# A change to a kernel

A Trainium2 kernel in raw Bass for eight cores. Each change is traced through the code before it is run; then its result is given, and at the end why.

## The inputs

From the reference program:

~~~python
kernel_name = 'mk_dlrm_tower_d1_rec_r8_9814b5'
~~~

The reference program's inputs, by name, type and shape, before any split over the cores:

~~~text
dense_ctx: float32 [2048, 16]
ids: int32 [2048, 40]
tbl_0: float32 [12500, 32]
tbl_1: float32 [1250, 32]
tbl_2: float32 [1000, 32]
tbl_3: float32 [12500, 32]
tbl_4: float32 [125000, 32]
tbl_5: float32 [125000, 32]
tbl_6: float32 [1000, 32]
tbl_7: float32 [125000, 32]
tbl_8: float32 [1250, 32]
tbl_9: float32 [1000, 32]
tbl_10: float32 [12500, 32]
tbl_11: float32 [1250, 32]
tbl_12: float32 [125000, 32]
tbl_13: float32 [12500, 32]
tbl_14: float32 [1250, 32]
tbl_15: float32 [1000, 32]
tbl_16: float32 [12500, 32]
tbl_17: float32 [12500, 32]
tbl_18: float32 [125000, 32]
tbl_19: float32 [12500, 32]
tbl_20: float32 [125000, 32]
tbl_21: float32 [1000, 32]
tbl_22: float32 [1000, 32]
tbl_23: float32 [1000, 32]
tbl_24: float32 [12500, 32]
tbl_25: float32 [12500, 32]
tbl_26: float32 [12500, 32]
tbl_27: float32 [1250, 32]
tbl_28: float32 [1000, 32]
tbl_29: float32 [1000, 32]
tbl_30: float32 [1000, 32]
tbl_31: float32 [12500, 32]
tbl_32: float32 [1000, 32]
tbl_33: float32 [1250, 32]
tbl_34: float32 [12500, 32]
tbl_35: float32 [1000, 32]
tbl_36: float32 [1000, 32]
tbl_37: float32 [1250, 32]
tbl_38: float32 [1000, 32]
tbl_39: float32 [12500, 32]
W_top1: float32 [796, 512]
b_top1: float32 [512]
W_top2: float32 [512, 256]
b_top2: float32 [256]
W_top3: float32 [256, 1]
L0_rec_W: float32 [780, 32, 32]
~~~

## The kernel

This version passes the check below.

~~~python
from contextlib import ExitStack
import numpy as np
import concourse.bass as bass
from concourse import mybir
from concourse.alu_op_type import AluOpType as ALU
F32 = mybir.dt.float32
I32 = mybir.dt.int32
ACT = mybir.ActivationFunctionType
CORES = 8
P = 128
FIELDS = 40
DIM = 32
PER = P // DIM
GROUPS = FIELDS // PER
BATCH = 2048
ROWS = BATCH // CORES
BT = ROWS // P
DENSE = 16
H1, H2 = 512, 256
M1, M2 = H1 // P, H2 // P
SMALL = (2, 6, 9, 15, 21, 22, 23, 28, 29, 30, 32, 35)
HOT = len(SMALL)
HOT_ROWS, LOW, LOW_BITS = 1000, 8, 3
HIGH = HOT_ROWS // LOW
HALVES = LOW * DIM // P
HOT_GROUPS = HOT // PER
KIND = "HHGHGGGGGG"
HOT_AT = [n for n in range(GROUPS) if KIND[n] == "H"]
COLD_AT = [n for n in range(GROUPS) if KIND[n] == "G"]
COLD = tuple(f for f in range(FIELDS) if f not in SMALL)
ORDER = [0] * FIELDS
for _i, _n in enumerate(HOT_AT):
    ORDER[PER * _n:PER * (_n + 1)] = SMALL[PER * _i:PER * (_i + 1)]
for _i, _n in enumerate(COLD_AT):
    ORDER[PER * _n:PER * (_n + 1)] = COLD[PER * _i:PER * (_i + 1)]
DIAGONAL = (((0, (1, 2)), (2, (3,)), (3, (0,))), ((1, (2, 3)),))
TILES = 4
def all_units():
    halves = [(n, h) for n in range(GROUPS) for h in range(n)]
    at = [[] for _ in range(GROUPS)]
    waiting = []
    for n in range(GROUPS):
        waiting += [(m, h) for m, h in halves if m == n]
        while len(waiting) > 1:
            two = sorted((waiting.pop(0), waiting.pop(0)), key=lambda x: x[1])
            at[n] += [("quad", two, 0), ("quad", two, 1)]
        if n % 2:
            at[n].append(("diagonal", n - 1))
    for half in waiting:
        at[GROUPS - 1].append(("half", half))
    return at
UNITS_AT = all_units()
UNIT_LIST = [u for us in UNITS_AT for u in us]
UNITS = len(UNIT_LIST)
TWO_BLOCKS = 2 * P // (TILES * PER)
LAST = UNITS // TWO_BLOCKS * TWO_BLOCKS
ZBLOCKS = 2 * (UNITS // TWO_BLOCKS) + 1
ZDENSE = (UNITS - LAST) * PER
SELS = P // (4 * PER)
assert UNITS - LAST == 2
def z_place(u, j):
    if u >= LAST:
        return ZBLOCKS - 1, DIM * j + PER * (u - LAST)
    r = u % TWO_BLOCKS
    return 2 * (u // TWO_BLOCKS) + j % 2, DIM * (2 * (r % 2) + j // 2) + PER * (r // 2)
FIRST_COL = []
_cols = 0
for _u in UNIT_LIST:
    if _u[0] == "quad":
        FIRST_COL.append(_cols if _u[2] == 0 else FIRST_COL[-1])
        _cols += 2 * P if _u[2] == 1 else 0
    else:
        FIRST_COL.append(_cols)
        _cols += TILES * P
W_COLS = _cols
PIECES = 5
def end_col(u):
    return FIRST_COL[u] + (2 if UNIT_LIST[u][0] == "quad" else TILES) * P
def tile_pairs(u):
    unit, out = UNIT_LIST[u], []
    for j in range(TILES):
        i, k = divmod(j, 2)
        if unit[0] == "quad":
            n, h = unit[1][k]
            q = 2 * unit[2] + i
            out.append((FIRST_COL[u] + P * k, [(q, PER * n + q, h, range(PER))]))
        elif unit[0] == "half":
            n, h = unit[1]
            out.append((FIRST_COL[u] + P * j, [(j, PER * n + j, h, range(PER))]))
        else:
            n = unit[1] + i
            out.append((FIRST_COL[u] + P * j, [(q, PER * n + q, n, places) for q, places in DIAGONAL[k]]))
    return out
def last_group(u):
    unit = UNIT_LIST[u]
    if unit[0] == "quad":
        return max(n for n, _ in unit[1])
    return unit[1][0] if unit[0] == "half" else unit[1] + 1
PIECE_ENDS = []
for _p in range(PIECES):
    _want = W_COLS * (_p + 1) // PIECES
    PIECE_ENDS.append(min((end_col(u) for u in range(UNITS) if end_col(u) >= _want), default=W_COLS))
PIECE_ENDS[-1] = W_COLS
PIECE_OF = [min(p for p in range(PIECES) if PIECE_ENDS[p] >= end_col(u)) for u in range(UNITS)]
T_RING = 3
PROD_RING = 6
WARM = 8
LATE = (2, 3)
def steps():
    order = [("warm",), ("one_hot", 0), ("one_hot", 1)]
    slots = []
    products = []
    waiting = []
    layer1 = []
    def slot(*what):
        slots.append(what)
        if what[0] in ("hot", "unit"):
            products.append(what)
        return len(slots) - 1
    def drain_two():
        u = waiting.pop(0)
        waiting.pop(0)
        order.append(("drain_units", u))
        if (u + 2) % TWO_BLOCKS == 0 or u + 2 == UNITS:
            blocks = sorted({z_place(u, j)[0] for j in range(TILES)})
            order.append(("zout", blocks))
            layer1.extend([("rest",)] + [("layer1", k, m) for k in blocks for m in range(M1) if m not in LATE])
    def piece_of_layer1():
        if layer1:
            order.append(layer1.pop(0))
    unit = 0
    for n in range(GROUPS):
        if KIND[n] == "H":
            g = HOT_AT.index(n)
            for half in range(HALVES):
                order.append(("fill_hot", slot("hot", g, half)))
            s = slot("turn", n)
            for half in range(HALVES):
                order.append(("drain_hot", s, g, half))
            order.append(("out", s, n))
            if g + 2 < HOT_GROUPS:
                order.append(("one_hot", g + 2))
        else:
            s = slot("turn", n)
            order += [("turn", s, n), ("out", s, n)]
        if n + 1 < GROUPS and KIND[n + 1] == "H" and n < 1:
            continue
        ready = [u for m in range(n + 1) for u in range(UNITS) if u >= unit and UNIT_LIST[u] in UNITS_AT[m]]
        while ready:
            if UNIT_LIST[ready[0]][0] == "quad":
                two = [ready.pop(0), ready.pop(0)]
                order.append(("fill_two", [slot("unit", u) for u in two], two))
            else:
                two = [ready.pop(0)]
                order.append(("fill_one", slot("unit", two[0]), two[0]))
            unit += len(two)
            while len(waiting) > 1:
                drain_two()
            piece_of_layer1()
            piece_of_layer1()
            waiting.extend(two)
    while len(waiting) > 1:
        drain_two()
    order += [x for x in layer1 if x != ("rest",)]
    late = slot("layer1")
    before_last = next(i for i, x in enumerate(order) if x == ("zout", [ZBLOCKS - 1])) - 1
    order[before_last:before_last] = [("late_layer1", late, k, m) for k in range(ZBLOCKS - 1) for m in LATE]
    order += [("late_layer1", late, ZBLOCKS - 1, m) for m in LATE]
    order.append(("layers23", slot("layer2"), slot("layer3")))
    return order, slots, products
ORDERED, SLOTS, PRODUCTS = steps()
PRODUCT_OF = {what: i for i, what in enumerate(PRODUCTS)}
PRODUCT_SLOT = [SLOTS.index(what) for what in PRODUCTS]
DRAINS = [x for x in ORDERED if x[0] in ("drain_hot", "drain_units")]
DRAIN_OF = {}
for _i, _x in enumerate(DRAINS):
    if _x[0] == "drain_hot":
        DRAIN_OF[PRODUCT_OF["hot", _x[2], _x[3]]] = _i
    else:
        DRAIN_OF[PRODUCT_OF["unit", _x[1]]] = DRAIN_OF[PRODUCT_OF["unit", _x[1] + 1]] = _i
DRAIN_OF_UNITS = {x[1]: i for i, x in enumerate(DRAINS) if x[0] == "drain_units"}
DRAIN_NUMBER = {x[1:]: i for i, x in enumerate(DRAINS)}
ZOUTS = [x[1] for x in ORDERED if x[0] == "zout"]
ZOUT_OF = {k: i for i, ks in enumerate(ZOUTS) for k in ks}
assert [x[2] for x in ORDERED if x[0] == "out"] == list(range(GROUPS))
assert [x for x in ORDERED if x[0] in ("drain_hot", "drain_units")] == DRAINS
def tower(nc, ids, hot_ids, consts, hot_tables, dense_t, place, tables, weights, w1, w2, out):
    with ExitStack() as ctx:
        def sb(name, shape, dt=F32):
            return ctx.enter_context(nc.sbuf_tensor(name, shape, dt))
        def ps(name, shape):
            return ctx.enter_context(nc.psum_tensor(name, shape, F32))
        def sem(name):
            return ctx.enter_context(nc.semaphore(name))
        idx = sb("idx", [P, BT, FIELDS], I32)
        hot_idx = sb("hot_idx", [P, HOT_GROUPS, PER * ROWS], I32)
        low = sb("low", [P, HOT_GROUPS, PER * ROWS], I32)
        high = sb("high", [P, 2, PER * ROWS], I32)
        one_hots = sb("one_hots", [P, 2, PER, ROWS])
        consts_sb = sb("consts_sb", [P, CONSTS])
        table = sb("table", [P, HOT, LOW * DIM])
        gathered = sb("gathered", [P, len(COLD_AT), BT, P])
        emb = sb("emb", [P, GROUPS, ROWS])
        w_sb = sb("w_sb", [P, W_COLS])
        prod = sb("prod", [P, PROD_RING, TILES, ROWS])
        z = sb("z", [P, ZBLOCKS, ROWS])
        dense = sb("dense", [DENSE, ROWS])
        place_sb = sb("place_sb", [DENSE, DIM])
        w1_sb = sb("w1_sb", [P, ZBLOCKS, H1])
        w2_sb = sb("w2_sb", [P, M1, H2])
        h1 = sb("h1", [P, M1, ROWS])
        h2 = sb("h2", [P, M2, ROWS])
        y = sb("y_sb", [1, ROWS])
        blank = sb("blank", [P, ROWS])
        blank2 = sb("blank2", [P, 1])
        ident = consts_sb[:, IDENT:IDENT + P]
        sel = consts_sb[:, SEL:SEL + SELS * DIM].rearrange("p (r m) -> p r m", r=SELS)
        fold = consts_sb[:, FOLD:FOLD + DIM]
        row_number = consts_sb[:, ROW:ROW + 1]
        low_number = consts_sb[:, LOWS:LOWS + HALVES]
        b1_sb = consts_sb[:, B1:B1 + M1]
        b2_sb = consts_sb[:, B2:B2 + M2]
        w3_sb = consts_sb[:, W3:W3 + M2]
        t_ps = ps("t_ps", [P, T_RING, TILES, ROWS])
        h1_ps = ps("h1_ps", [P, M1 - len(LATE), ROWS])
        z_ps = ps("z_ps", [P, 2, ROWS])
        idx_loaded = sem("idx_loaded")
        hot_loaded = [sem(f"hot_loaded{g}") for g in range(HOT_GROUPS)]
        consts_loaded = sem("consts_loaded")
        table_loaded = [sem(f"table_loaded{g}") for g in range(HOT_GROUPS)]
        dense_loaded = sem("dense_loaded")
        w_loaded = [sem(f"w_loaded{p}") for p in range(PIECES)]
        w1_loaded = sem("w1_loaded")
        w2_loaded = sem("w2_loaded")
        gather_done = [sem(f"gather_done{i}") for i in range(len(COLD_AT))]
        blank_ready = sem("blank_ready")
        low_ready = sem("low_ready")
        high_ready = sem("high_ready")
        hot_ready = sem("hot_ready")
        t_ready = sem("t_ready")
        p_ready = sem("p_ready")
        drained = sem("drained")
        turned = sem("turned")
        emb_ready = sem("emb_ready")
        z_out = sem("z_out")
        h1_ready = sem("h1_ready")
        a1_ready = sem("a1_ready")
        h2_ready = sem("h2_ready")
        a2_ready = sem("a2_ready")
        y_ready = sem("y_ready")
        y_copied = sem("y_copied")
        y_stored = sem("y_stored")
        block = ctx.enter_context(nc.Block())
        @block.sync
        def _(sp):
            def load_hot(g):
                own = slice(PER * g, PER * (g + 1))
                sp.dma_start(hot_idx[:, g, :], hot_ids[g:g + 1, :].broadcast_to([P, PER * ROWS])).then_inc(hot_loaded[g], 16)
                if g == 0:
                    sp.dma_start(consts_sb[:, :], consts).then_inc(consts_loaded, 16)
                sp.dma_start(table[:, own, :], hot_tables[:, own, :]).then_inc(table_loaded[g], 16)
            def load_weights(p):
                first = PIECE_ENDS[p - 1] if p else 0
                sp.dma_start(w_sb[:, first:PIECE_ENDS[p]], weights[:, first:PIECE_ENDS[p]]).then_inc(w_loaded[p], 16)
            sp.dma_start(idx[:, :, :], ids).then_inc(idx_loaded, 16)
            load_hot(0)
            load_hot(1)
            load_weights(0)
            load_hot(2)
            for p in range(1, PIECES):
                load_weights(p)
                if p == 2:
                    sp.dma_start(w1_sb[:, :, :], w1).then_inc(w1_loaded, 16)
            sp.dma_start(w2_sb[:, :, :], w2).then_inc(w2_loaded, 16)
            sp.dma_start(dense[:, :], dense_t).then_inc(dense_loaded, 16)
            sp.dma_start(place_sb[:, :], place).then_inc(dense_loaded, 16)
        @block.gpsimd
        def _(pool):
            pool.wait_ge(idx_loaded, 16)
            for i, n in enumerate(COLD_AT):
                for q in range(PER):
                    k = PER * n + q
                    for t in range(BT):
                        nc.gpsimd.indirect_dma_start(
                            gathered[:, i, t, DIM * q:DIM * (q + 1)], None, tables[ORDER[k]],
                            bass.IndirectOffsetOnAxis(ap=idx[:, t, k:k + 1], axis=0),
                        ).then_inc(gather_done[i], 16)
        @block.tensor
        def _(pe):
            def warm():
                pe.wait_ge(blank_ready, 1)
                for _ in range(WARM):
                    nc.tensor.matmul(z_ps[:, 0, :], blank[:, 0:P], blank[:, :], start=True, stop=True)
            def slot_free(s):
                if s < T_RING:
                    return
                what = SLOTS[s - T_RING]
                if what[0] == "turn":
                    pe.wait_ge(emb_ready, what[1] + 1)
                else:
                    pe.wait_ge(p_ready, PRODUCT_OF[what] + 1)
            def fill_hot(s):
                _, g, half = SLOTS[s]
                slot_free(s)
                if half == 0:
                    pe.wait_ge(table_loaded[g], 16)
                    pe.wait_ge(hot_ready, g + 1)
                for q in range(PER):
                    last = nc.tensor.matmul(t_ps[:, s % T_RING, q, :], table[0:HIGH, PER * g + q, P * half:P * (half + 1)],
                                            one_hots[0:HIGH, g % 2, q, :], start=True, stop=True)
                last.then_inc(t_ready, 1)
            def drain_hot(s, g, half):
                i = PRODUCT_OF["hot", g, half]
                if half == 0:
                    slot_free(s)
                    pe.wait_ge(consts_loaded, 16)
                pe.wait_ge(p_ready, i + 1)
                for q in range(PER):
                    last = nc.tensor.matmul(t_ps[DIM * q:DIM * (q + 1), s % T_RING, 0, :], fold,
                                            prod[:, i % PROD_RING, q, :], start=(half == 0), stop=(half == HALVES - 1))
                last.then_inc(drained, 1)
            def turn(s, n):
                i = COLD_AT.index(n)
                slot_free(s)
                pe.wait_ge(consts_loaded, 16)
                pe.wait_ge(gather_done[i], 16 * PER * BT)
                for t in range(BT):
                    last = nc.tensor.transpose(t_ps[:, s % T_RING, 0, P * t:P * (t + 1)], gathered[:, i, t, :], ident)
                last.then_inc(turned, 1)
            def tile(s, u, j):
                col, fields = tile_pairs(u)[j]
                q, f = fields[0][:2]
                rows = slice(DIM * q, DIM * (q + 1)) if UNIT_LIST[u][0] == "quad" else slice(0, P)
                return nc.tensor.matmul(t_ps[:, s % T_RING, j, :], w_sb[rows, col:col + P],
                                        emb[rows, f // PER, :], start=True, stop=True)
            def fill_one(s, u):
                pe.wait_ge(w_loaded[PIECE_OF[u]], 16)
                pe.wait_ge(emb_ready, last_group(u) + 1)
                slot_free(s)
                for j in range(TILES):
                    last = tile(s, u, j)
                last.then_inc(t_ready, 1)
            def fill_two(s, u):
                pe.wait_ge(w_loaded[PIECE_OF[u[1]]], 16)
                pe.wait_ge(emb_ready, last_group(u[1]) + 1)
                slot_free(s[0])
                slot_free(s[1])
                tile(s[0], u[0], 0)
                tile(s[0], u[0], 2)
                tile(s[1], u[1], 0)
                tile(s[1], u[1], 2)
                tile(s[0], u[0], 1)
                tile(s[0], u[0], 3).then_inc(t_ready, 1)
                tile(s[1], u[1], 1)
                tile(s[1], u[1], 3).then_inc(t_ready, 1)
            def drain_units(u):
                i = PRODUCT_OF["unit", u], PRODUCT_OF["unit", u + 1]
                pe.wait_ge(consts_loaded, 16)
                if u % TWO_BLOCKS == 0 and u:
                    pe.wait_ge(z_out, u // TWO_BLOCKS)
                pe.wait_ge(p_ready, i[1] + 1)
                if u < LAST:
                    r = u % TWO_BLOCKS // 2
                    for c in range(4):
                        last = nc.tensor.matmul(z_ps[DIM * c:DIM * (c + 1), :, :], sel[:, r, :],
                                                prod[:, i[c // 2] % PROD_RING, 2 * (c % 2):2 * (c % 2) + 2, :],
                                                start=(r == 0), stop=(r == SELS - 1))
                else:
                    for r in range(2):
                        for j in range(TILES):
                            last = nc.tensor.matmul(z_ps[DIM * j:DIM * (j + 1), 0, :], sel[:, r, :],
                                                    prod[:, i[r] % PROD_RING, j, :], start=(r == 0), stop=(r == 1))
                            if r == 0 and j == 0:
                                pe.wait_ge(dense_loaded, 32)
                                nc.tensor.matmul(z_ps[0:DIM, 0, :], place_sb[:, :], dense[:, :], start=False, stop=False)
                last.then_inc(drained, 1)
            def layer1(k, m):
                if m == 0:
                    pe.wait_ge(w1_loaded, 16)
                    pe.wait_ge(z_out, ZOUT_OF[k] + 1)
                last = nc.tensor.matmul(h1_ps[:, m, :], w1_sb[:, k, P * m:P * (m + 1)], z[:, k, :],
                                        start=(k == 0 and m == 0), stop=(k == ZBLOCKS - 1), skip_group_check=True)
                if k == ZBLOCKS - 1 and m == M1 - len(LATE) - 1:
                    last.then_inc(h1_ready, 1)
            def late_layer1(s, k, m):
                if (k, m) == (0, LATE[0]):
                    slot_free(s)
                last = nc.tensor.matmul(t_ps[:, s % T_RING, m - LATE[0], :], w1_sb[:, k, P * m:P * (m + 1)], z[:, k, :],
                                        start=(k == 0 and m == LATE[0]), stop=(k == ZBLOCKS - 1), skip_group_check=True)
                if (k, m) == (ZBLOCKS - 1, M1 - 1):
                    last.then_inc(h1_ready, 1)
            def layers23(s2, s3):
                pe.wait_ge(w2_loaded, 16)
                slot_free(s2)
                slot_free(s3)
                for k in range(M1):
                    pe.wait_ge(a1_ready, k + 1)
                    for m in range(M2):
                        last = nc.tensor.matmul(t_ps[:, s2 % T_RING, 2 * m, :], w2_sb[:, k, P * m:P * (m + 1)], h1[:, k, :],
                                                start=(k == 0), stop=(k == M1 - 1))
                        if k == M1 - 1:
                            last.then_inc(h2_ready, 1)
                for k in range(M2):
                    pe.wait_ge(a2_ready, k + 1)
                    last = nc.tensor.matmul(t_ps[0:1, s3 % T_RING, 0, :], w3_sb[:, k:k + 1], h2[:, k, :],
                                            start=(k == 0), stop=(k == M2 - 1))
                last.then_inc(y_ready, 1)
            for step, *a in ORDERED:
                if step == "warm":
                    warm()
                elif step == "fill_hot":
                    fill_hot(*a)
                elif step == "drain_hot":
                    drain_hot(*a)
                elif step == "turn":
                    turn(*a)
                elif step == "fill_one":
                    fill_one(*a)
                elif step == "fill_two":
                    fill_two(*a)
                elif step == "drain_units":
                    drain_units(*a)
                elif step == "layer1":
                    layer1(*a)
                elif step == "late_layer1":
                    late_layer1(*a)
                elif step == "layers23":
                    layers23(*a)
        @block.scalar
        def _(act):
            def emb_out(s, n):
                if KIND[n] == "H":
                    act.wait_ge(drained, DRAIN_NUMBER[s, HOT_AT.index(n), HALVES - 1] + 1)
                else:
                    act.wait_ge(turned, COLD_AT.index(n) + 1)
                nc.scalar.copy(emb[:, n, :], t_ps[:, s % T_RING, 0, :]).then_inc(emb_ready, 1)
            def zout(blocks):
                u = TWO_BLOCKS * (blocks[0] // 2 + 1) - 2 if len(blocks) == 2 else LAST
                act.wait_ge(drained, DRAIN_OF_UNITS[u] + 1)
                n = len(blocks)
                nc.scalar.copy(z[:, blocks[0]:blocks[0] + n, :], z_ps[:, 0:n, :]).then_inc(z_out, 1)
            def layers123(late, s2, s3):
                for m in range(M1):
                    act.wait_ge(h1_ready, m // 2 + 1)
                    source = t_ps[:, late % T_RING, m - LATE[0], :] if m in LATE else h1_ps[:, m, :]
                    nc.scalar.activation(h1[:, m, :], source, ACT.Relu, bias=b1_sb[:, m:m + 1]).then_inc(a1_ready, 1)
                for m in range(M2):
                    act.wait_ge(h2_ready, m + 1)
                    nc.scalar.activation(h2[:, m, :], t_ps[:, s2 % T_RING, 2 * m, :], ACT.Relu,
                                         bias=b2_sb[:, m:m + 1]).then_inc(a2_ready, 1)
                act.wait_ge(y_ready, 1)
                nc.scalar.copy(y[0:1, :], t_ps[0:1, s3 % T_RING, 0, :]).then_inc(y_copied, 1)
                act.wait_ge(y_copied, 1)
                act.dma_start(out, y[0:1, :]).then_inc(y_stored, 16)
            act.wait_ge(blank_ready, 1)
            nc.scalar.activation(blank2[:, :], blank[:, 0:1], ACT.Relu)
            act.wait_ge(consts_loaded, 16)
            for step, *a in ORDERED:
                if step == "out":
                    emb_out(*a)
                elif step == "zout":
                    zout(*a)
                elif step == "layers23":
                    layers123(SLOTS.index(("layer1",)), *a)
            act.wait_ge(y_stored, 16)
        @block.vector
        def _(dve):
            def one_hot(g):
                dve.wait_ge(hot_loaded[g], 16)
                nc.vector.tensor_scalar(high[:, g % 2, :], hot_idx[:, g, :], LOW_BITS, None,
                                        ALU.logical_shift_right).then_inc(high_ready, 1)
                nc.vector.tensor_scalar(low[:, g, :], hot_idx[:, g, :], LOW - 1, None, ALU.bitwise_and).then_inc(low_ready, 1)
                if g == 0:
                    dve.wait_ge(consts_loaded, 16)
                if g >= 2:
                    dve.wait_ge(t_ready, PRODUCT_OF["hot", g - 2, HALVES - 1] + 1)
                dve.wait_ge(high_ready, g + 1)
                nc.vector.tensor_scalar(one_hots[0:HIGH, g % 2, :, :].rearrange("p q b -> p (q b)"), high[0:HIGH, g % 2, :],
                                        row_number[0:HIGH], None, ALU.is_equal).then_inc(hot_ready, 1)
            def product(i):
                what, s = PRODUCTS[i], PRODUCT_SLOT[i]
                dve.wait_ge(t_ready, i + 1)
                if i >= PROD_RING:
                    dve.wait_ge(drained, DRAIN_OF[i - PROD_RING] + 1)
                if what[0] == "hot":
                    product_hot(i, s, *what[1:])
                else:
                    product_unit(i, s, what[1])
            def product_hot(i, s, g, half):
                dve.wait_ge(low_ready, g + 1)
                nc.vector.scalar_tensor_tensor(prod[:, i % PROD_RING, :, :].rearrange("p q b -> p (q b)"), low[:, g, :],
                                               low_number[:, half:half + 1],
                                               t_ps[:, s % T_RING, :, :].rearrange("p q b -> p (q b)"),
                                               ALU.is_equal, ALU.mult).then_inc(p_ready, 1)
            def product_unit(i, s, u):
                unit = UNIT_LIST[u]
                result, first = (x.rearrange("p (i k) b -> p i k b", i=2) for x in
                                 (prod[:, i % PROD_RING, :, :], t_ps[:, s % T_RING, :, :]))
                if unit[0] == "quad":
                    h, g = (x[1] for x in unit[1])
                    second = emb[:, h:g + 1:max(g - h, 1), :].unsqueeze(1)
                elif unit[0] == "half":
                    second = emb[:, unit[1][1]:unit[1][1] + 1, :].unsqueeze(1)
                else:
                    second = emb[:, unit[1]:unit[1] + 2, :].unsqueeze(2)
                dve.wait_ge(emb_ready, last_group(u) + 1)
                nc.vector.tensor_tensor(result, first, second.broadcast_to([P, 2, 2, ROWS]), ALU.mult).then_inc(p_ready, 1)
            nc.vector.memset(blank[:, :], 0.0).then_inc(blank_ready, 1)
            for step, *a in ORDERED:
                if step == "one_hot":
                    one_hot(*a)
                elif step == "fill_hot":
                    product(PRODUCT_OF[SLOTS[a[0]]])
                elif step == "fill_one":
                    product(PRODUCT_OF[SLOTS[a[0]]])
                elif step == "fill_two":
                    for s in a[0]:
                        product(PRODUCT_OF[SLOTS[s]])
IDENT = 0
SEL = IDENT + P
FOLD = SEL + SELS * DIM
ROW = FOLD + DIM
LOWS = ROW + 1
B1 = LOWS + HALVES
B2 = B1 + M1
W3 = B2 + M2
CONSTS = W3 + M2 + 3
def pair_number(i, j):
    return i * FIELDS - i * (i + 1) // 2 + (j - i - 1)
def pair_of(first, second):
    return pair_number(min(first, second), max(first, second)), first > second
def build(shapes):
    nc = bass.Bass("TRN2", target_bir_lowering=False)
    aps = {k: nc.dram_tensor(k, shape, mybir.dt.from_np(dtype), kind="ExternalInput").ap()
           for k, (shape, dtype) in shapes.items()}
    out = nc.dram_tensor("y", (1, ROWS), F32, kind="ExternalOutput").ap()
    tower(nc, aps["ids"], aps["hot_ids"], aps["consts"], aps["hot_tables"], aps["dense_t"], aps["place"],
          {f: aps[f"tbl_{f}"] for f in COLD}, aps["weights"], aps["w1"], aps["w2"], out)
    return nc
def kernel(**inputs):
    from concourse.bass_utils import run_bass_kernel_spmd
    a = {k: np.asarray(v) for k, v in inputs.items()}
    pairs = a["L0_rec_W"]
    turned = pairs.transpose(0, 2, 1)
    weights = np.zeros((PER, DIM, W_COLS // DIM, DIM), np.float32)
    w1 = np.zeros((P, ZBLOCKS, H1), np.float32)
    for u in range(UNITS):
        for j, (col, fields) in enumerate(tile_pairs(u)):
            block, row = z_place(u, j)
            for q, field, h, places in fields:
                for p in places:
                    k, is_turned = pair_of(ORDER[field], ORDER[PER * h + p])
                    weights[q, :, col // DIM + p, :] = turned[k] if is_turned else pairs[k]
                    w1[row + p, block] = a["W_top1"][k]
    w1[ZDENSE:ZDENSE + DENSE, ZBLOCKS - 1] = a["W_top1"][-DENSE:]
    place = np.zeros((DENSE, DIM), np.float32)
    place[np.arange(DENSE), ZDENSE + np.arange(DENSE)] = 1.0
    consts = np.zeros((P, CONSTS), np.float32)
    consts[np.arange(P), IDENT + np.arange(P)] = 1.0
    for r in range(SELS):
        for p in range(PER):
            consts[DIM * p:DIM * (p + 1), SEL + DIM * r + PER * r + p] = 1.0
    consts[np.arange(P), FOLD + np.arange(P) % DIM] = 1.0
    consts[:, ROW] = np.arange(P)
    for half in range(HALVES):
        consts[:, LOWS + half] = P // DIM * half + np.arange(P) // DIM
    consts[:, B1:B1 + M1] = a["b_top1"].reshape(M1, P).T
    consts[:, B2:B2 + M2] = a["b_top2"].reshape(M2, P).T
    consts[:, W3:W3 + M2] = a["W_top3"].reshape(M2, P).T
    hot_tables = np.zeros((P, HOT, LOW * DIM), np.float32)
    for i, f in enumerate(SMALL):
        hot_tables[:HIGH, i, :] = a[f"tbl_{f}"].reshape(HIGH, LOW * DIM)
    shared = {
        "weights": weights.reshape(P, W_COLS),
        "w1": w1,
        "place": place,
        "consts": consts,
        "hot_tables": hot_tables,
        "w2": np.ascontiguousarray(a["W_top2"].reshape(M1, P, H2).transpose(1, 0, 2)),
    }
    for f in COLD:
        shared[f"tbl_{f}"] = np.ascontiguousarray(a[f"tbl_{f}"])
    ids = a["ids"][:, list(ORDER)].reshape(CORES, BT, P, FIELDS).transpose(0, 2, 1, 3)
    hot_ids = a["ids"][:, list(SMALL)].reshape(CORES, ROWS, HOT_GROUPS, PER).transpose(0, 2, 3, 1)
    hot_ids = hot_ids.reshape(CORES, HOT_GROUPS, PER * ROWS)
    dense_t = a["dense_ctx"].reshape(CORES, ROWS, DENSE).transpose(0, 2, 1)
    maps = [{**shared, "ids": np.ascontiguousarray(ids[c]), "hot_ids": np.ascontiguousarray(hot_ids[c]),
             "dense_t": np.ascontiguousarray(dense_t[c])}
            for c in range(CORES)]
    nc = build({k: (v.shape, v.dtype) for k, v in maps[0].items()})
    r = run_bass_kernel_spmd(nc, maps, core_ids=list(range(CORES)))
    return np.concatenate([r.results[c]["y"].reshape(ROWS, 1) for c in range(CORES)])
~~~

## The check

Each version is built for the chip and then run in the instruction-level simulator with its race detector on. The run must end, and the outputs must be finite and agree with the reference within bounds. A version can fail by a data race, a semaphore race, a deadlock, NaN or inf, wrong values, a read of memory that it has not written, or a refusal by the build. The simulator fills memory that was never written with NaN and refuses most reads of bytes that still belong to an earlier tile.

## Change 1, to the kernel above

~~~diff
--- before.py
+++ after.py
@@ -18,15 +18,20 @@
 DENSE = 16
 H1, H2 = 512, 256
 M1, M2 = H1 // P, H2 // P
-SMALL = (2, 6, 9, 15, 21, 22, 23, 28, 29, 30, 32, 35)
-HOT = len(SMALL)
-HOT_ROWS, LOW, LOW_BITS = 1000, 8, 3
-HIGH = HOT_ROWS // LOW
-HALVES = LOW * DIM // P
-HOT_GROUPS = HOT // PER
 KIND = "HHGHGGGGGG"
 HOT_AT = [n for n in range(GROUPS) if KIND[n] == "H"]
 COLD_AT = [n for n in range(GROUPS) if KIND[n] == "G"]
+HOT_GROUPS = len(HOT_AT)
+SMALL = (2, 6, 9, 15, 21, 22, 23, 28, 29, 30, 32, 35, 36, 38, 1, 8, 11, 14, 27, 33)[:PER * HOT_GROUPS]
+SMALL_ROWS = (1000,) * 14 + (1250,) * 6
+HOT = len(SMALL)
+GROUP_ROWS = [max(SMALL_ROWS[PER * g:PER * (g + 1)]) for g in range(HOT_GROUPS)]
+LOW_BITS = [3 if rows <= 8 * P else 4 for rows in GROUP_ROWS]
+LOW = [1 << bits for bits in LOW_BITS]
+HIGH = [-(-rows // low) for rows, low in zip(GROUP_ROWS, LOW)]
+PARTS = [low * DIM // P for low in LOW]
+TABLE_COLS = [PER * low * DIM for low in LOW]
+TABLE_AT = [sum(TABLE_COLS[:g]) for g in range(HOT_GROUPS + 1)]
 COLD = tuple(f for f in range(FIELDS) if f not in SMALL)
 ORDER = [0] * FIELDS
 for _i, _n in enumerate(HOT_AT):
@@ -132,11 +137,12 @@
     for n in range(GROUPS):
         if KIND[n] == "H":
             g = HOT_AT.index(n)
-            for half in range(HALVES):
-                order.append(("fill_hot", slot("hot", g, half)))
+            order += [("fill_hot", slot("hot", g, 0)), ("fill_hot", slot("hot", g, 1))]
             s = slot("turn", n)
-            for half in range(HALVES):
-                order.append(("drain_hot", s, g, half))
+            for part in range(PARTS[g]):
+                order.append(("drain_hot", s, g, part))
+                if part + 2 < PARTS[g]:
+                    order.append(("fill_hot", slot("hot", g, part + 2)))
             order.append(("out", s, n))
             if g + 2 < HOT_GROUPS:
                 order.append(("one_hot", g + 2))
@@ -193,12 +199,12 @@
         def sem(name):
             return ctx.enter_context(nc.semaphore(name))
         idx = sb("idx", [P, BT, FIELDS], I32)
-        hot_idx = sb("hot_idx", [P, HOT_GROUPS, PER * ROWS], I32)
-        low = sb("low", [P, HOT_GROUPS, PER * ROWS], I32)
-        high = sb("high", [P, 2, PER * ROWS], I32)
+        hot_idx = sb("hot_idx", [P, 2, PER * ROWS], I32)
+        low = sb("low", [P, 2, PER * ROWS], I32)
+        high = sb("high", [P, PER * ROWS], I32)
         one_hots = sb("one_hots", [P, 2, PER, ROWS])
         consts_sb = sb("consts_sb", [P, CONSTS])
-        table = sb("table", [P, HOT, LOW * DIM])
+        table = sb("table", [P, TABLE_AT[-1]])
         gathered = sb("gathered", [P, len(COLD_AT), BT, P])
         emb = sb("emb", [P, GROUPS, ROWS])
         w_sb = sb("w_sb", [P, W_COLS])
@@ -217,7 +223,7 @@
         sel = consts_sb[:, SEL:SEL + SELS * DIM].rearrange("p (r m) -> p r m", r=SELS)
         fold = consts_sb[:, FOLD:FOLD + DIM]
         row_number = consts_sb[:, ROW:ROW + 1]
-        low_number = consts_sb[:, LOWS:LOWS + HALVES]
+        low_number = consts_sb[:, LOWS:LOWS + max(PARTS)]
         b1_sb = consts_sb[:, B1:B1 + M1]
         b2_sb = consts_sb[:, B2:B2 + M2]
         w3_sb = consts_sb[:, W3:W3 + M2]
@@ -254,11 +260,14 @@
         @block.sync
         def _(sp):
             def load_hot(g):
-                own = slice(PER * g, PER * (g + 1))
-                sp.dma_start(hot_idx[:, g, :], hot_ids[g:g + 1, :].broadcast_to([P, PER * ROWS])).then_inc(hot_loaded[g], 16)
+                own = slice(TABLE_AT[g], TABLE_AT[g + 1])
+                if g >= 2:
+                    sp.wait_ge(low_ready, g - 1)
+                    sp.wait_ge(high_ready, g - 1)
+                sp.dma_start(hot_idx[:, g % 2, :], hot_ids[g:g + 1, :].broadcast_to([P, PER * ROWS])).then_inc(hot_loaded[g], 16)
                 if g == 0:
                     sp.dma_start(consts_sb[:, :], consts).then_inc(consts_loaded, 16)
-                sp.dma_start(table[:, own, :], hot_tables[:, own, :]).then_inc(table_loaded[g], 16)
+                sp.dma_start(table[0:HIGH[g], own], hot_tables[0:HIGH[g], own]).then_inc(table_loaded[g], 16)
             def load_weights(p):
                 first = PIECE_ENDS[p - 1] if p else 0
                 sp.dma_start(w_sb[:, first:PIECE_ENDS[p]], weights[:, first:PIECE_ENDS[p]]).then_inc(w_loaded[p], 16)
@@ -266,8 +275,9 @@
             load_hot(0)
             load_hot(1)
             load_weights(0)
-            load_hot(2)
             for p in range(1, PIECES):
+                if p + 1 < HOT_GROUPS:
+                    load_hot(p + 1)
                 load_weights(p)
                 if p == 2:
                     sp.dma_start(w1_sb[:, :, :], w1).then_inc(w1_loaded, 16)
@@ -300,24 +310,25 @@
                 else:
                     pe.wait_ge(p_ready, PRODUCT_OF[what] + 1)
             def fill_hot(s):
-                _, g, half = SLOTS[s]
+                _, g, part = SLOTS[s]
                 slot_free(s)
-                if half == 0:
+                if part == 0:
                     pe.wait_ge(table_loaded[g], 16)
                     pe.wait_ge(hot_ready, g + 1)
                 for q in range(PER):
-                    last = nc.tensor.matmul(t_ps[:, s % T_RING, q, :], table[0:HIGH, PER * g + q, P * half:P * (half + 1)],
-                                            one_hots[0:HIGH, g % 2, q, :], start=True, stop=True)
+                    col = TABLE_AT[g] + LOW[g] * DIM * q + P * part
+                    last = nc.tensor.matmul(t_ps[:, s % T_RING, q, :], table[0:HIGH[g], col:col + P],
+                                            one_hots[0:HIGH[g], g % 2, q, :], start=True, stop=True)
                 last.then_inc(t_ready, 1)
-            def drain_hot(s, g, half):
-                i = PRODUCT_OF["hot", g, half]
-                if half == 0:
+            def drain_hot(s, g, part):
+                i = PRODUCT_OF["hot", g, part]
+                if part == 0:
                     slot_free(s)
                     pe.wait_ge(consts_loaded, 16)
                 pe.wait_ge(p_ready, i + 1)
                 for q in range(PER):
                     last = nc.tensor.matmul(t_ps[DIM * q:DIM * (q + 1), s % T_RING, 0, :], fold,
-                                            prod[:, i % PROD_RING, q, :], start=(half == 0), stop=(half == HALVES - 1))
+                                            prod[:, i % PROD_RING, q, :], start=(part == 0), stop=(part == PARTS[g] - 1))
                 last.then_inc(drained, 1)
             def turn(s, n):
                 i = COLD_AT.index(n)
@@ -430,7 +441,7 @@
         def _(act):
             def emb_out(s, n):
                 if KIND[n] == "H":
-                    act.wait_ge(drained, DRAIN_NUMBER[s, HOT_AT.index(n), HALVES - 1] + 1)
+                    act.wait_ge(drained, DRAIN_NUMBER[s, HOT_AT.index(n), PARTS[HOT_AT.index(n)] - 1] + 1)
                 else:
                     act.wait_ge(turned, COLD_AT.index(n) + 1)
                 nc.scalar.copy(emb[:, n, :], t_ps[:, s % T_RING, 0, :]).then_inc(emb_ready, 1)
@@ -467,16 +478,21 @@
         def _(dve):
             def one_hot(g):
                 dve.wait_ge(hot_loaded[g], 16)
-                nc.vector.tensor_scalar(high[:, g % 2, :], hot_idx[:, g, :], LOW_BITS, None,
+                if g >= 1:
+                    dve.wait_ge(hot_ready, g)
+                nc.vector.tensor_scalar(high[:, :], hot_idx[:, g % 2, :], LOW_BITS[g], None,
                                         ALU.logical_shift_right).then_inc(high_ready, 1)
-                nc.vector.tensor_scalar(low[:, g, :], hot_idx[:, g, :], LOW - 1, None, ALU.bitwise_and).then_inc(low_ready, 1)
+                if g >= 2:
+                    dve.wait_ge(p_ready, PRODUCT_OF["hot", g - 2, PARTS[g - 2] - 1] + 1)
+                nc.vector.tensor_scalar(low[:, g % 2, :], hot_idx[:, g % 2, :], LOW[g] - 1, None,
+                                        ALU.bitwise_and).then_inc(low_ready, 1)
                 if g == 0:
                     dve.wait_ge(consts_loaded, 16)
                 if g >= 2:
-                    dve.wait_ge(t_ready, PRODUCT_OF["hot", g - 2, HALVES - 1] + 1)
+                    dve.wait_ge(t_ready, PRODUCT_OF["hot", g - 2, PARTS[g - 2] - 1] + 1)
                 dve.wait_ge(high_ready, g + 1)
-                nc.vector.tensor_scalar(one_hots[0:HIGH, g % 2, :, :].rearrange("p q b -> p (q b)"), high[0:HIGH, g % 2, :],
-                                        row_number[0:HIGH], None, ALU.is_equal).then_inc(hot_ready, 1)
+                nc.vector.tensor_scalar(one_hots[0:HIGH[g], g % 2, :, :].rearrange("p q b -> p (q b)"),
+                                        high[0:HIGH[g], :], row_number[0:HIGH[g]], None, ALU.is_equal).then_inc(hot_ready, 1)
             def product(i):
                 what, s = PRODUCTS[i], PRODUCT_SLOT[i]
                 dve.wait_ge(t_ready, i + 1)
@@ -486,10 +502,10 @@
                     product_hot(i, s, *what[1:])
                 else:
                     product_unit(i, s, what[1])
-            def product_hot(i, s, g, half):
+            def product_hot(i, s, g, part):
                 dve.wait_ge(low_ready, g + 1)
-                nc.vector.scalar_tensor_tensor(prod[:, i % PROD_RING, :, :].rearrange("p q b -> p (q b)"), low[:, g, :],
-                                               low_number[:, half:half + 1],
+                nc.vector.scalar_tensor_tensor(prod[:, i % PROD_RING, :, :].rearrange("p q b -> p (q b)"), low[:, g % 2, :],
+                                               low_number[:, part:part + 1],
                                                t_ps[:, s % T_RING, :, :].rearrange("p q b -> p (q b)"),
                                                ALU.is_equal, ALU.mult).then_inc(p_ready, 1)
             def product_unit(i, s, u):
@@ -521,7 +537,7 @@
 FOLD = SEL + SELS * DIM
 ROW = FOLD + DIM
 LOWS = ROW + 1
-B1 = LOWS + HALVES
+B1 = LOWS + max(PARTS)
 B2 = B1 + M1
 W3 = B2 + M2
 CONSTS = W3 + M2 + 3
@@ -562,14 +578,18 @@
             consts[DIM * p:DIM * (p + 1), SEL + DIM * r + PER * r + p] = 1.0
     consts[np.arange(P), FOLD + np.arange(P) % DIM] = 1.0
     consts[:, ROW] = np.arange(P)
-    for half in range(HALVES):
-        consts[:, LOWS + half] = P // DIM * half + np.arange(P) // DIM
+    for part in range(max(PARTS)):
+        consts[:, LOWS + part] = P // DIM * part + np.arange(P) // DIM
     consts[:, B1:B1 + M1] = a["b_top1"].reshape(M1, P).T
     consts[:, B2:B2 + M2] = a["b_top2"].reshape(M2, P).T
     consts[:, W3:W3 + M2] = a["W_top3"].reshape(M2, P).T
-    hot_tables = np.zeros((P, HOT, LOW * DIM), np.float32)
+    hot_tables = np.zeros((P, TABLE_AT[-1]), np.float32)
     for i, f in enumerate(SMALL):
-        hot_tables[:HIGH, i, :] = a[f"tbl_{f}"].reshape(HIGH, LOW * DIM)
+        g, q = divmod(i, PER)
+        rows = np.zeros((HIGH[g] * LOW[g], DIM), np.float32)
+        rows[:SMALL_ROWS[i]] = a[f"tbl_{f}"]
+        col = TABLE_AT[g] + LOW[g] * DIM * q
+        hot_tables[:HIGH[g], col:col + LOW[g] * DIM] = rows.reshape(HIGH[g], LOW[g] * DIM)
     shared = {
         "weights": weights.reshape(P, W_COLS),
         "w1": w1,
~~~

### Trace

1. The diff, in order.
- Constants: `SMALL` is now cut by `[:PER * HOT_GROUPS]`. `LOW`, `LOW_BITS`, `HIGH`, `PARTS` become lists per hot group. `TABLE_COLS` and `TABLE_AT` are new.
- `steps()`: two fills, then a drain per part, with further fills interleaved.
- SBUF: `hot_idx` and `low` have two slots, `high` has one, `table` is flat.
- `low_number` has width `max(PARTS)`.
- SP: `load_hot` gets waits for g >= 2, a row-limited table DMA, and a new place for group 2.
- PE: `fill_hot` and `drain_hot` index by part.
- Scalar: `emb_out` uses `PARTS`.
- DVE: `one_hot` gains waits on `hot_ready` and `p_ready`; `product_hot` reads `low[:, g % 2, :]`.
- Host: `B1`, the constants and `hot_tables` packing.

2. Values. `KIND` is still "HHGHGGGGGG", so `HOT_AT` = [0, 1, 3] and `HOT_GROUPS` = 3. `SMALL` is the first 12 entries, the same fields as before, so `COLD` and `ORDER` are the same. `GROUP_ROWS` = [1000, 1000, 1000]; 1000 <= 1024 gives bits 3, `LOW` = [8, 8, 8], `HIGH` = [125]*3, `PARTS` = 8*32/128 = 2 each. `TABLE_COLS` = 1024 each and `TABLE_AT` = [0, 1024, 2048, 3072]. `PER` and `GROUPS` stand above `KIND`, so no name is used early.

3. Does any old scalar use survive? `HALVES` stood in `steps`, `low_number`, `drain_hot`, `emb_out`, `one_hot`, `B1` and the host loop; each is rewritten. `HIGH` stood in `fill_hot`, `one_hot` and the host table; all are now indexed. `HOT_ROWS` served only the old `HIGH`. None remains.

4. Schedule. For g = 0: fill part 0, fill part 1, the turn slot, drain 0, drain 1. The test `part + 2 < PARTS[g]` is 2 < 2 at part 0 and 3 < 2 at part 1, false in both, so no third fill appears. Slots are 0, 1, 2 for group 0 and 3, 4, 5 for group 1: the order equals the earlier one. `PRODUCT_OF` hot (0,0) = 0, (0,1) = 1, (1,0) = 2, (1,1) = 3. Drain start flags are True at part 0 and stop at part 1, as they were.

5. Could the group 2 load into `hot_idx[:, 0, :]` overwrite ids that group 0 still reads? Readers in slot 0 are the shift into `high` and the mask into `low`, each for g = 0. They increment `high_ready` and `low_ready` to 1. SP has `sp.wait_ge(low_ready, g - 1)` and `sp.wait_ge(high_ready, g - 1)`, both 1 for g = 2, ahead of the DMA. VectorE is a strict FIFO, and each semaphore's first increment is the g = 0 instruction, so value 1 proves each read finished. The earlier DMA into the slot had reached DVE through `hot_loaded[0]` >= 16. Nothing else reads the slot, and g = 2 reads wait for `hot_loaded[2]` >= 16, a semaphore of its own. Ordered both ways.

6. Can the SP waits stall the queue? SP issues idx, hot 0 with consts, hot 1 and weights 0, then waits. `low_ready` and `high_ready` reach 1 after `hot_loaded[0]` alone, and the `consts_loaded` wait comes after both of those instructions; consts has been issued too. DVE's first instructions are the blank memset and `one_hot(0)`, with no PE dependence before those two increments. SP then issues hot 2, weights 1, weights 2, w1, weights 3, weights 4. For p = 2, 3, 4 the test p + 1 < 3 fails, so group 2 is loaded exactly once. No cycle.

7. Is the single `high` buffer safe? Its reader is the `is_equal` of group g - 1, which increments `hot_ready` to g. For g = 1 the wait is `hot_ready` >= 1 and for g = 2 it is 2, both before the shift that writes `high`. That reader had itself waited `high_ready` for the prior write, closing the write-after-write pair. The new reader waits `high_ready` >= g + 1, so the read-after-write that DVE's drain does not protect is covered by a semaphore.

8. Is `low[:, 0, :]` overwritten too early at g = 2? Its readers are products 0 and 1. The wait is `p_ready` >= 1 + 1 = 2. On DVE the sequence is one_hot 0, one_hot 1, product 0, product 1, one_hot 2 (appended after `out` of group 0), so both products are issued before the wait; it cannot wait on itself. Product 0 needs PE fill 0, which needs `table_loaded[0]` and `hot_ready` >= 1: present. Group 1's products 2 and 3 read slot 1, which g = 2 does not touch. Group 2's products wait `low_ready` >= 3.

9. `one_hots` slot 0 at g = 2: the matmuls of hot (0,0) and (0,1) read it; the wait is `t_ready` >= 2. The Trainium skill states that matmuls start and complete in program order, so the second fill's increment covers both. The wait on the write by group 0 is implied through PE's `hot_ready` >= 1.

10. Table bytes. The DMA fills `table[0:125, 1024g:1024(g+1)]`; rows 125 to 127 stay unwritten. Does anything read them? `fill_hot` reads `table[0:HIGH[g], col:col + P]` only, with contraction over 125 rows, paired with `one_hots[0:125]`. Columns for g = 2, q = 3, part = 1: 2048 + 768 + 128 = 2944, to 3072, the exact end. First: 0 to 128. The DMA with 125 partitions uses fewer engines (largest divisor up to 16 is 5), yet the count still ends at 16 on a private semaphore.

11. Host packing. `rows` is [1000, 32], filled wholly from a 1000-row table since the first 14 `SMALL_ROWS` are 1000, then reshaped to [125, 256] at column 1024g + 256q. Row id = 8*high + low lands at partition high, column 32*low. Part 0 holds low 0 to 3, matching `LOWS` values 4*part + p // 32. The values equal the earlier ones.

12. Operands and space. The shift and mask are int32 SBUF to SBUF on DVE as before; `scalar_tensor_tensor` still has one PSUM tensor, with SBUF inputs at partition 0. `hot_idx` drops from 12288 to 8192 bytes per partition, `low` likewise, `high` from 8192 to 4096; `table` stays 12288. Space only shrinks. `CONSTS` keeps its width.

13. The numbers and instruction stream match the earlier version apart from buffer reuse. The riskiest new access is the group 2 DMA into `hot_idx` slot 0, closed by SP's two waits at 1; next is the rewrite of `low` slot 0, closed by `p_ready` >= 2. No fault was met on any schedule, so a pass is expected.

Verdict before the run: it passes the check (chance of passing: 95 in 100).

### Result

The version passed the check.

## Why change 1 passed

A near version failed with a data race:

~~~text
RaceCondition: Single-core race (core 0)
WRITE(high) without proper synchronization with prior op READ(high) which is DVE instruction #4, but this WRITE is only synchronized with DVE instructions through #2.
Prior Instruction I-880 : DVE TensorScalarPtr out=[dt.float32@one_hots_set:[[2048, 125], [1, 1024]]] in=[dt.int32@high_set:[[1024, 125], [1, 1024]], dt.float32@consts_sb_set+416:[[430, 125], [1, 1]]] op0=AluOpType.is_equal reverse0=False op1=AluOpType.bypass reverse1=False apply_transpose=False is_tensor_scalar_addr=False is_scalar_tensor_tensor=False is_tensor_tensor_scan=False negate_second_output=False  update:S[hot_ready]++1
[cut]
~~~

From that version to this one:

~~~diff
--- before.py
+++ after.py
@@ -479,6 +479,10 @@
             def one_hot(g):
                 dve.wait_ge(hot_loaded[g], 16)
+                if g >= 1:
+                    dve.wait_ge(hot_ready, g)
                 nc.vector.tensor_scalar(high[:, :], hot_idx[:, g % 2, :], LOW_BITS[g], None,
                                         ALU.logical_shift_right).then_inc(high_ready, 1)
+                if g >= 2:
+                    dve.wait_ge(p_ready, PRODUCT_OF["hot", g - 2, PARTS[g - 2] - 1] + 1)
                 nc.vector.tensor_scalar(low[:, g % 2, :], hot_idx[:, g % 2, :], LOW[g] - 1, None,
                                         ALU.bitwise_and).then_inc(low_ready, 1)
~~~

The place that could most easily have broken is the single `high` buffer, written by every `one_hot(g)` and read by the `is_equal` of the group before. The line that keeps it right is `dve.wait_ge(hot_ready, g)` under `if g >= 1:`. The previous group's `is_equal` raises `hot_ready` to g only when it completes, so the next shift cannot write `high` before that read has ended.

The near version lacked that wait. Its message names exactly this pair: WRITE(high) against READ(high) by the `is_equal` instruction that updates `S[hot_ready]`, with the write synchronized only through DVE instruction #2. The rule comes from the message: queue order alone does not order two DVE instructions on the same buffer for the detector.

The second added wait, `dve.wait_ge(p_ready, PRODUCT_OF["hot", g - 2, PARTS[g - 2] - 1] + 1)`, orders the rewrite of `low[:, 0, :]` at g = 2 after product 1, which read it. The message does not show that pair; a version with only this wait missing is not run. The reuse of `hot_idx[:, 0, :]` is held by the SP waits on `low_ready` and `high_ready` at 1. With `HOT_GROUPS` = 3 and `PARTS` = 2 in every group, the schedule and the table values stay as before.

On a chip. No chip run of this version is shown, and a pass in the simulator leaves that open.

The trace in hindsight. The forecast was right. Step 7 decided it, with steps 5 and 8 closing the other two reused buffers.

Step 4 holds: "the order equals the earlier one" is true, recounted as slots 0, 1, 2 and 3, 4, 5. Step 13 is loose: besides the buffer reuse, the table DMAs now carry 125 rows in place of 128, as step 10 says, and the SP and DVE streams have new waits. Step 6's single load of group 2 holds: at p = 1 the test is 2 < 3, and at p = 2 it is 3 < 3. Step 10's last column, 2048 + 768 + 128 + 128 = 3072, equals `TABLE_AT[-1]`, and 125 partitions give k = 5.

No step rested on left-out lines. The pass leaves no doubt open in the simulator.

To carry over. When a change folds a per-group or two-slot buffer into fewer slots, check that each rewrite waits for the readers of that slot, and that a wait or an explicit drain stands between them even where reader and writer share the DVE queue.
